# A change to a kernel

A Trainium2 kernel in Tile for eight cores. Each change is traced through the code before it is run; then its result is given, and at the end why.

## The inputs

From the reference program:

~~~python
kernel_name = 'mk_macaron_d1_jaxref_r4_c984bd'
~~~

The reference program's inputs, by name, type and shape, before any split over the cores:

~~~text
L0_attn_x: bfloat16 [16, 512, 256]
L0_attn_time_mix_k: bfloat16 [1, 1, 256]
L0_attn_time_mix_v: bfloat16 [1, 1, 256]
L0_attn_time_mix_r: bfloat16 [1, 1, 256]
L0_attn_time_decay: bfloat16 [16, 16]
L0_attn_time_first: bfloat16 [16, 16]
L0_attn_Wk: bfloat16 [256, 256]
L0_attn_Wv: bfloat16 [256, 256]
L0_attn_Wr: bfloat16 [256, 256]
L0_attn_Wo: bfloat16 [256, 256]
L0_attn_ln_g: bfloat16 [256]
L0_attn_ln_b: bfloat16 [256]
L0_ffn_gate_weight: bfloat16 [8, 256]
L0_ffn_w_gate: bfloat16 [8, 128, 256]
L0_ffn_w_up: bfloat16 [8, 128, 256]
L0_ffn_w_down: bfloat16 [8, 256, 128]
L0_ffn_ws_gate: bfloat16 [256, 256]
L0_ffn_ws_up: bfloat16 [256, 256]
L0_ffn_ws_down: bfloat16 [256, 256]
~~~

## The kernel

This version passes the check below.

~~~python
from collections import defaultdict
import concourse.bass as bass
import concourse.tile as tile
from concourse import mybir
from concourse.libnrt import PhysicalAddress, get_dma_mask_from_physical, logical_to_physical_core_id
BF = mybir.dt.bfloat16
F32 = mybir.dt.float32
ACT = mybir.ActivationFunctionType
ALU = mybir.AluOpType
PSUM = bass.MemoryType.PSUM
DRAM = bass.MemoryType.DRAM
EPS = 1e-5
def input_shard_spec():
    return {"L0_attn_x": (("core_a", "core_b", "hbm"), None, None)}
def chain(*gens):
    for g in gens:
        yield from g
def run(gen):
    for _ in gen:
        pass
def ahead(gen, n):
    for _ in range(n):
        next(gen)
def take(gen, n):
    for _ in range(n):
        yield next(gen)
def merge(a, b):
    live = [a, b]
    while live:
        for g in list(live):
            if next(g, live) is live:
                live.remove(g)
class Traced:
    def __init__(self, engine):
        self.engine, self.trace = engine, []
    def __getattr__(self, name):
        call = getattr(self.engine, name)
        if name == "dma_start" and self.engine.engine != mybir.EngineType.Pool:
            return call
        def traced(*args, **kw):
            self.trace.append(call(*args, **kw))
            return self.trace[-1]
        return traced
class Core:
    def __init__(self, nc):
        self.sync = nc.sync
        self.tensor, self.vector, self.scalar, self.gpsimd = (Traced(e) for e in (nc.tensor, nc.vector, nc.scalar, nc.gpsimd))
class Kern:
    def __init__(self, tc, ins, outs):
        self.tc, self.nc, self.ins, self.out = tc, Core(tc.nc), ins, outs[0]
        self.by_hand = False
    def run(self):
        tc = self.tc
        with (
            tc.tile_pool(name="const", bufs=1) as self.const,
            tc.tile_pool(name="act", bufs=1) as self.ap,
            tc.tile_pool(name="work", bufs=2) as self.wk,
            tc.tile_pool(name="small", bufs=4) as self.sm,
            tc.tile_pool(name="hid", bufs=10) as self.hid,
            tc.tile_pool(name="dram", bufs=2, space=DRAM) as self.dram,
            tc.tile_pool(name="ps_tr", bufs=1, space=PSUM) as self.ps_tr,
            tc.tile_pool(name="ps_at", bufs=2, space=PSUM) as self.ps_at,
            tc.tile_pool(name="ps_gu", bufs=4, space=PSUM) as self.ps_gu,
        ):
            self.body()
    def urgent(self, gen):
        while True:
            with self.tc.high_priority():
                if next(gen, self) is self:
                    return
            yield
    def behind(self, inst, target):
        if not self.by_hand:
            return
        self.after(inst, target)
    def after(self, inst, target):
        info = mybir.DependencyInfo(mybir.DependencyClass.NoSync, mybir.DependencyReason.SCHED_ONLY)
        self.tc.add_manual_dep(inst.ins, target.ins.name, info, reason="order")
    def placed(self, key, inst):
        self.mark[key] = inst
        if key in self.hold:
            self.behind(inst, self.hold.pop(key))
        return inst
    def wtr(self):
        return self.ps_at.tile([128, 512], F32, name="at")[:].bitcast(BF)
    def body(self):
        nc, tc, ap = self.nc, self.tc, self.ap
        self.mark, self.hold = defaultdict(lambda: None), {}
        self.dmas()
        xs = [[self.x[s][:, j] for j in range(4)] for s in range(2)]
        v = [[ap.tile([128, 256], F32, name=f"x1_{s}_{j}")[:] for j in range(4)] for s in range(2)]
        with tc.high_priority():
            self.gate_weights()
            self.lraw = self.raw_logits(0, self.ps_at.tile([128, 512], F32, name="at"))
            prep = self.ffn_prep(0, xs[0], first=True, parts=2)
            run(prep)
        self.late_loads()
        m = self.mark
        self.hold = {"1.st0": m["0.ve"], "1.st2": m["0.xn2"], "1.xn0": m["0.xTd"], "1.xn1": m["0.xTa"], "1.nb0": m["0.cT"], "0.hu": m["0.cT"], "0.gu110": m["0.cp"]}
        prep = self.ffn_prep(1, xs[1], first=True)
        merge(self.ffn_gu(0, on_pool=(), plan=[(ic, t0, 256) for t0 in (0, 256) for ic in range(2)] + [(ic, 0, 512) for ic in range(2, 10)]), take(prep, 5))
        with tc.high_priority():
            run(self.ffn_down(0, xs[0], v[0]))
        self.hold = {"logits": m["0.gu911"], "1.lraw": m["0.hv"]}
        run(self.urgent(prep))
        run(self.urgent(self.attn_weights()))
        with tc.tile_pool(name="late", bufs=1) as late:
            self.tail(late, xs, v)
    def tail(self, ap, xs, v):
        nc, tc = self.nc, self.tc
        every = [ap.tile([128, 8, 1024], BF, name="every_a")] + [ap.tile([128, 8, n], BF, name=f"every_b{i}") for i, n in enumerate((512, 256, 256))]
        mine = [ap.tile([128, 1024], BF, name="mine_a")] + [ap.tile([128, n], BF, name=f"mine_b{i}") for i, n in enumerate((512, 256, 256))]
        merge(self.urgent(self.attn(0, v[0])), chain(self.ffn_gu(1, on_pool=(), on_act=(1, 2, 3, 4, 5, 6, 7, 8)), self.ffn_down(1, xs[1], v[1])))
        m = self.mark
        for k in ("hu", "hv"):
            for j in range(4):
                self.behind(m[f"0.ao{j}"], m["1." + k])
        prep = self.ffn_prep(0, v[0], parts=2)
        with tc.high_priority():
            ahead(prep, 6)
        self.halves_order(0)
        for a, b in (("0.xTd0", "0.ve2"), ("1.y35", "0.tr1"), ("1.dn0", "0.xn0"), ("0.st2", "1.dn0"), ("1.dn1", "0.ve2"), ("1.dn2", "0.xn2"), ("1.dn3", "0.xn2")):
            self.behind(m[a], m[b])
        self.hold = {"1.st0": m["0.xTd"]}
        merge(prep, self.urgent(self.attn(1, v[1])))
        pow_a = m["1.pow"]
        prep = self.ffn_prep(1, v[1], parts=2, halves=True)
        with tc.high_priority():
            ahead(prep, 6)
        self.halves_order(1)
        nc.gpsimd.tensor_copy(every[0][:, 0, 0:2], self.xT[1][:, 0, 256:258])
        with tc.collective(replica_groups=[list(range(8))], shared_outs=[e[:] for e in every], sems=4) as cc:
            with tc.high_priority():
                ahead(prep, 6)
            merge(prep, chain(self.ffn_gu(0, plan=[(0, 0, 256), (1, 0, 256), (0, 256, 256), (1, 256, 256)] + [(ic, 0, 512) for ic in range(2, 10)], on_pool=(), on_act=(1, 2, 3, 4, 5, 6, 7, 8, 9)), self.ffn_down(0, v[0], [mine[0][:, j * 256:(j + 1) * 256] for j in range(4)])))
            self.arrange(0)
            self.send(cc, 0, every[0], mine[0])
            down = self.ffn_down(1, v[1], [mine[i][:, k * 256:(k + 1) * 256] for i, k in ((1, 0), (1, 1), (2, 0), (3, 0))])
            run(self.ffn_gu(1, on_pool=(), plan=[(ic, 0, 256) for ic in range(10)]))
            second = self.ffn_gu(1, on_pool=(), plan=[(ic, 256, 256) for ic in range(10)])
            ahead(second, 2)
            ahead(down, 2)
            self.arrange(1)
            self.send(cc, 1, every[1], mine[1])
            run(second)
            for i in (2, 3):
                ahead(down, 1)
                self.arrange(i)
                self.send(cc, i, every[i], mine[i])
            run(down)
            self.write(every, mine)
    def arrange(self, part):
        pass
    def halves_order(self, s):
        m = self.mark
        self.behind(m[f"{s}.ao2"], m[f"{s}.ve0"])
        self.behind(m[f"{s}.nb0"], m[f"{s}.ao3"])
        self.behind(m[f"{s}.st2"], m[f"{s}.xn0"])
    def write(self, every, mine):
        nc = self.nc
        ov = self.out[:, :, :].rearrange("(r s) (j p) c -> s j p r c", s=2, p=128)
        for arm in self.tc.SwitchCoreId([mybir.EngineType.SP], n=256):
            if arm.logical % 8 == 0:
                for i, (s, j0) in enumerate(((0, 0), (1, 0), (1, 2), (1, 3))):
                    n = mine[i].shape[1] // 256
                    nc.sync.dma_start(out=ov[s, j0:j0 + n, :, 0].rearrange("j p c -> p j c"), in_=mine[i][:].rearrange("p (j c) -> p j c", j=n))
                    for k in range(n):
                        nc.sync.dma_start(out=ov[s, j0 + k][:, 1:], in_=every[i][:, 1:, k * 256:(k + 1) * 256])
    def send(self, cc, i, dst, src):
        for arm in self.tc.SwitchCoreId([mybir.EngineType.Pool], n=256):
            r = arm.logical % 8
            base = arm.logical - r
            phys = [logical_to_physical_core_id(base + k, arm.node_id_4) for k in range(8)]
            if r:
                to = PhysicalAddress.from_phys(phys[0], node_id=arm.node_id_4)
                cc.remote_dma(dst[:, r], src[:], remote_sem=cc.sems[i], pid=to.pnc, routing_id=to.rid, dma_engine_mask=get_dma_mask_from_physical(phys[r], phys[0]))
            else:
                cc.wait_entry_barrier(synchronizes=[dst[:]])
                inc = sum(get_dma_mask_from_physical(p, phys[0]).bit_count() for p in phys[1:])
                cc.wait_inc(cc.sems[i], inc, acquire=[dst[:]])
    def dmas(self):
        nc, const, ins = self.nc, self.const, self.ins
        x = ins["L0_attn_x"]
        q, q2 = nc.sync, nc.scalar
        def transposed(name, src):
            rows, cols = src.shape
            t = const.tile([128, cols // 128, rows], BF, name=name)
            q.dma_start_transpose(out=t[:], in_=src)
            return t
        self.x = [const.tile([128, 4, 256], BF, name=f"x{s}") for s in range(2)]
        self.gn = const.tile([8, 256], BF, name="gate_nat")
        xj = [x[s].rearrange("(j p) c -> p j c", p=128) for s in range(2)]
        q.dma_start(out=self.x[0][:, 0:2], in_=xj[0][:, 0:2])
        q2.dma_start(out=self.x[0][:, 2:4], in_=xj[0][:, 2:4])
        q.dma_start(out=self.x[1][:, 0:2], in_=xj[1][:, 0:2])
        q2.dma_start(out=self.x[1][:, 2:4], in_=xj[1][:, 2:4])
        q2.dma_start(out=self.gn[:], in_=ins["L0_ffn_gate_weight"][:, :])
        self.gu = [[transposed("sg_T", ins["L0_ffn_ws_gate"][:, :])], [transposed("su_T", ins["L0_ffn_ws_up"][:, :])]]
        self.xr = [transposed("xr0", x[0])]
        for e in range(0, 8, 4):
            for w, n in enumerate(("w_gate", "w_up")):
                self.gu[w].append(transposed(f"{n}{e}_T", ins["L0_ffn_" + n][e:e + 4].rearrange("e i h -> (e i) h")))
        self.sdT = transposed("sd_T", ins["L0_ffn_ws_down"][:, :])
        self.consts()
        self.vec = const.tile([8, 256], BF, name="vec_nat")
        nc.gpsimd.memset(self.vec[:], 0.0)
        names = ["time_mix_k", "time_mix_v", "time_mix_r", "time_decay", "time_first", "ln_g", "ln_b"]
        for i, n in enumerate(names):
            v = ins["L0_attn_" + n]
            v = v.rearrange("a b c -> (a b) c") if len(v.shape) == 3 else (v[:, :].flatten() if len(v.shape) == 2 else v[:]).rearrange("(a c) -> a c", a=1)
            self.hold["0.pow"] = nc.gpsimd.dma_start(out=self.vec[i:i + 1, :], in_=v)
    def late_loads(self):
        nc, const, ins = self.nc, self.const, self.ins
        self.wdT = [const.tile([128, 1, 1024], BF, name=f"wd{i}_T") for i in range(2)]
        self.wa = const.tile([128, 4, 2, 256], BF, name="wa_T")
        xr1 = const.tile([128, 2, 512], BF, name="xr1")
        for i, t in enumerate(self.wdT):
            d = nc.sync.dma_start_transpose(out=t[:], in_=ins["L0_ffn_w_down"][i * 4:i * 4 + 4].rearrange("e h i -> (e h) i"))
            self.after(d, self.mark["0.cd"])
        self.after(self.mark["0.cb"], d)
        for t, src in [(xr1[:], ins["L0_attn_x"][1])] + [(self.wa[:, i], ins["L0_attn_" + n][:, :]) for i, n in enumerate(["Wk", "Wv", "Wr", "Wo"])]:
            self.after(nc.sync.dma_start_transpose(out=t, in_=src), self.mark["0.cb"])
        self.xr.append(xr1)
    def w_gu(self, w, ic, kc):
        t = self.gu[w][0 if ic < 2 else 1 + (ic - 2) // 4]
        e = ic if ic < 2 else (ic - 2) % 4
        return t[:, kc, e * 128:(e + 1) * 128]
    def w_down(self, ic):
        return self.sdT[:, ic] if ic < 2 else self.wdT[(ic - 2) // 4][:, 0, (ic - 2) % 4 * 256:(ic - 2) % 4 * 256 + 256]
    def consts(self):
        nc, const = self.nc, self.const
        self.ident = const.tile([128, 128], BF, name="ident")
        self.ones = const.tile([128, 128], BF, name="ones")
        nc.gpsimd.memset(self.ones[:], 1.0)
        nc.gpsimd.affine_select(out=self.ident[:], in_=self.ones[:], compare_op=ALU.is_equal, fill=0.0, base=0, pattern=[[-1, 128]], channel_multiplier=1)
        self.nhalf = const.tile([128, 8], F32, name="nhalf")
        nc.gpsimd.memset(self.nhalf[:], -0.5)
        self.avg = const.tile([128, 128], BF, name="avg")
        nc.gpsimd.memset(self.avg[:], 1.0 / 256)
        self.e = const.tile([128, 2], F32, name="euler")
        nc.gpsimd.memset(self.e[:], 2.718281828459045)
        warm = const.tile([128, 8], F32, name="warm")
        nc.scalar.activation(warm[:], self.nhalf[:], ACT.Silu)
        self.xT, self.cb, self.h = [None, None], [None, None], [None, None]
        self.busy = const.tile([128, 512], BF, name="busy")
        nc.vector.memset(self.busy[:], 0.0)
        self.spin(9)
    def spin(self, n, target=None):
        p = self.ps_gu.tile([128, 512], F32, name="gu")
        for _ in range(n):
            i = self.nc.tensor.matmul(p[:], self.busy[:, :128], self.busy[:], start=True, stop=True)
            if target:
                self.behind(i, target)
        return i
    def gate_weights(self):
        nc, const = self.nc, self.const
        self.gT = const.tile([128, 2, 8], BF, name="gT")
        pt = self.wtr()
        for kc in range(2):
            nc.tensor.transpose(pt[:, kc * 8:kc * 8 + 8], self.gn[:, kc * 128:(kc + 1) * 128], self.ident[:8, :8])
        nc.vector.tensor_copy(self.gT[:].rearrange("p a b -> p (a b)"), pt[:, :16])
        sp = self.ps_at.tile([128, 512], F32, name="at")
        for kc in range(2):
            nc.tensor.matmul(sp[:, :8], self.ones[:], self.gT[:, kc], start=kc == 0, stop=kc == 1)
        self.gsum = const.tile([128, 8], F32, name="gsum")
        nc.vector.tensor_copy(self.gsum[:], sp[:, :8])
    def attn_weights(self):
        nc, const, ident = self.nc, self.const, self.ident
        vT = self.vT = const.tile([128, 2, 8], F32, name="vT")
        pt = self.wtr()
        for kc in range(2):
            nc.tensor.transpose(pt[:, kc * 8:kc * 8 + 8], self.vec[:, kc * 128:(kc + 1) * 128], ident[:8, :8])
        nc.vector.tensor_copy(vT[:].rearrange("p a b -> p (a b)"), pt[:, :16])
        self.dec = const.tile([128, 2], F32, name="dec")
        nc.gpsimd.tensor_tensor(self.dec[:], self.e[:], vT[:, :, 3], ALU.pow)
        om = const.tile([128, 2, 3], F32, name="om")
        nc.vector.tensor_scalar(om[:], vT[:, :, 0:3], -1.0, 1.0, ALU.mult, ALU.add)
        wm = self.wm = const.tile([128, 3, 2, 2, 256], BF, name="wm")
        wo = self.wa[:, 3]
        wog = const.tile([128, 2, 256], BF, name="wog")
        for w in range(4):
            for kc in range(2):
                p = self.wa[:, w, kc]
                if w < 3:
                    self.behind(nc.gpsimd.tensor_scalar(wm[:, w, 0, kc], p, vT[:, kc, w:w + 1], None, ALU.mult), self.mark["0.hp6.256"])
                    i = nc.scalar.activation(wm[:, w, 1, kc], p, ACT.Copy, scale=om[:, kc, w:w + 1])
                else:
                    i = nc.scalar.activation(wog[:, kc], p, ACT.Copy, scale=vT[:, kc, 5:6])
                self.behind(i, self.mark["0.sg"])
            yield
        woT = self.woT = const.tile([128, 2, 256], BF, name="woT")
        mp = self.ps_at.tile([128, 512], F32, name="at")
        for kc in range(2):
            nc.tensor.matmul(mp[:, :256], self.avg[:], wog[:, kc], start=kc == 0, stop=kc == 1)
        for kc in range(2):
            nc.vector.tensor_tensor(woT[:, kc, :256], wog[:, kc], mp[:, :256], ALU.subtract)
        bb = const.tile([128, 2, 128], BF, name="bb")
        for kc in range(2):
            nc.vector.tensor_scalar(bb[:, kc], self.ones[:], vT[:, kc, 6:7], None, ALU.mult)
        bp = self.ps_at.tile([128, 512], F32, name="at")
        for kc in range(2):
            nc.tensor.matmul(bp[:, :256], bb[:, kc], wo[:, kc], start=kc == 0, stop=kc == 1)
        self.obias = const.tile([128, 256], F32, name="obias")
        nc.scalar.copy(self.obias[:], bp[:, :256])
    def rstd(self, s, var, n=4, rs=None):
        nc = self.nc
        ve = self.sm.tile([128, 4], F32, name=f"ve{s}")
        if rs is None:
            rs = self.sm.tile([128, 4], F32, name=f"rs{s}")
        self.placed(f"{s}.ve", nc.vector.tensor_scalar(ve[:, :n], var, 0.0, EPS, ALU.max, ALU.add))
        self.placed(f"{s}.pow", nc.gpsimd.tensor_tensor(rs[:, :n], ve[:, :n], self.nhalf[:, :n], ALU.pow))
        return rs
    def norm_T(self, s, xin, outs, parts=1):
        nc = self.nc
        n = 4 // parts
        mv = self.mv = self.sm.tile([128, 4, 2], F32, name=f"mv{s}")
        self.rs = self.sm.tile([128, 4], F32, name=f"rs{s}")
        for j0 in range(0, 4, n):
            for j in range(j0, j0 + n):
                st = self.sm.tile([128, 6], F32, name=f"st{s}")
                self.placed(f"{s}.st{j}", nc.vector.bn_stats(st[:], xin[j]))
                nc.vector.bn_aggr(mv[:, j], st[:])
                yield
            rs = self.rstd(s, mv[:, j0:j0 + n, 1], n, self.rs[:, j0:j0 + n])
            self.mark[f"{s}.ve{j0}"] = self.mark[f"{s}.ve"]
            nb = self.sm.tile([128, 4], F32, name=f"nb{s}")
            self.placed(f"{s}.nb{j0}", nc.vector.scalar_tensor_tensor(nb[:, :n], mv[:, j0:j0 + n, 0], -1.0, rs[:, :n], ALU.mult, ALU.mult))
            pt = [self.ps_tr.tile([128, 1024], BF, name=f"tr{s}"), self.wtr()]
            for i, j in enumerate(range(j0, j0 + n)):
                xn = self.wk.tile([128, 256], BF, name=f"xn{j}_{s}", bufs=1)
                if j % 2 == 0:
                    i0 = nc.vector.tensor_scalar(xn[:], xin[j], mv[:, j, 0:1], rs[:, i:i + 1], ALU.subtract, ALU.mult)
                else:
                    i0 = nc.scalar.activation(xn[:], xin[j], ACT.Identity, bias=nb[:, i:i + 1], scale=rs[:, i:i + 1])
                self.placed(f"{s}.xn{j}", i0)
                for kc in range(2):
                    self.placed(f"{s}.tr{j}", nc.tensor.transpose(pt[kc][:, i * 128:(i + 1) * 128], xn[:, kc * 128:(kc + 1) * 128], self.ident[:]))
            cols = slice(j0 * 128, (j0 + n) * 128)
            self.mark[f"{s}.xTd{j0}"] = self.placed(f"{s}.xTd", nc.vector.tensor_copy(outs[0][:, cols], pt[0][:, :n * 128]))
            self.placed(f"{s}.xTa", nc.scalar.copy(outs[1][:, cols], pt[1][:, :n * 128]))
            yield
    def ffn_prep(self, s, xin, first=False, parts=1, halves=False):
        xT = self.xT[s] = self.wk.tile([128, 2, 512], BF, name=f"xT{s}", bufs=1)
        yield from self.norm_T(s, xin, (xT[:, 0], xT[:, 1]), parts)
        mv, rs = self.mv, self.rs
        if halves:
            self.cb[s] = []
            for j0 in (0, 2):
                yield from self.router(s, xT, first, mv, rs, j0, 2)
        else:
            yield from self.router(s, xT, first, mv, rs)
    def logits(self, lgp, xT, j0=0, n=4):
        for j in range(j0, j0 + n):
            for kc in range(2):
                i = self.nc.tensor.matmul(lgp[:, (j - j0) * 8:(j - j0) * 8 + 8], xT[:, kc, j * 128:(j + 1) * 128], self.gT[:, kc], start=kc == 0, stop=kc == 1)
                if j + kc == j0:
                    self.placed("logits", i)
        self.mark["logits_end"] = i
    def raw_logits(self, s, lgp):
        nc = self.nc
        self.logits(lgp, self.xr[s])
        lraw = self.const.tile([128, 32], F32, name=f"lraw{s}")
        self.placed(f"{s}.lraw", nc.vector.tensor_copy(lraw[:], lgp[:, :32]))
        return lraw
    def router(self, s, xT, first, mv, rs, j0=0, n=4):
        nc, wk = self.nc, self.wk
        small = lambda nm, shape=[128, n, 8], dt=F32: self.sm.tile(shape, dt, name=f"{nm}_{s}_{n}", bufs=2)
        fl = lambda t: t[:].rearrange("p a b -> p (a b)")
        bc = lambda v: v.rearrange("p (j o) -> p j o", o=1).to_broadcast([128, n, 8])
        m = n * 8
        if first:
            lgp = self.lraw if s == 0 else self.raw_logits(s, self.ps_tr.tile([128, 512], F32, name=f"tr{s}"))
        else:
            lgp = self.ps_tr.tile([128, 512], F32, name=f"tr{s}") if n == 4 else self.ps_at.tile([128, 512], F32, name="at")
            self.logits(lgp, xT, j0, n)
        lz = small("lz")
        if first:
            ms, lg = small("ms"), small("lg")
            nc.vector.tensor_tensor(ms[:], self.gsum[:].rearrange("p (o e) -> p o e", o=1).to_broadcast([128, n, 8]), mv[:, :, 0:1].to_broadcast([128, n, 8]), ALU.mult)
            nc.vector.tensor_tensor(fl(lg), lgp[:, :m], fl(ms), ALU.subtract)
            nc.vector.scalar_tensor_tensor(lz[:], lg[:], 1e-30, bc(rs[:, :n]), ALU.add, ALU.mult)
        else:
            nc.vector.tensor_scalar(fl(lz), lgp[:, :m], 1e-30, None, ALU.add)
        yield
        sl, rl, mk, sc, cw = small("sl"), small("rl"), small("mk"), small("sc"), small("cw")
        t8, den, rd = small("t8"), small("den", [128, n]), small("rd", [128, n])
        nc.scalar.activation(fl(sl), fl(lz), ACT.Silu)
        for j in range(n):
            nc.vector.max(t8[:, j], lz[:, j])
        nc.vector.reciprocal(fl(rl), fl(lz))
        nc.vector.tensor_tensor(mk[:], lz[:], t8[:, :, 1:2].to_broadcast([128, n, 8]), ALU.is_ge)
        nc.vector.tensor_tensor(fl(mk), fl(mk), fl(rl), ALU.mult)
        yield
        nc.vector.tensor_tensor(fl(sc), fl(sl), fl(mk), ALU.mult)
        nc.vector.tensor_reduce(den[:], sc[:], mybir.AxisListType.X, ALU.add)
        nc.vector.tensor_scalar(den[:], den[:], 1e-20, None, ALU.add)
        nc.vector.reciprocal(rd[:], den[:])
        nc.vector.tensor_scalar(fl(cw), fl(sc), 2.5, None, ALU.mult)
        cb16 = small("cb16", [128, 8, n], BF)
        nc.vector.tensor_tensor(cb16[:].rearrange("p e j -> p j e"), cw[:], bc(rd[:]), ALU.mult)
        cp = self.ps_tr.tile([128, 1024], BF, name=f"tr{s}") if n == 4 else self.wtr()
        self.mark[f"{s}.cp"] = nc.tensor.transpose(cp[:m, :128], cb16[:].rearrange("p e j -> p (e j)"), self.ident[:])
        cT = self.cT = small("cT", [m, 128], BF)
        self.placed(f"{s}.cT", nc.vector.tensor_copy(cT[:], cp[:m, :128]))
        cd = self.dram.tile([m, 128], BF, name=f"cd{s}_{n}")
        self.mark[f"{s}.cd"] = nc.sync.dma_start(out=cd[:], in_=cT[:])
        if n < 4:
            c = wk.tile([128, 8, n * 128], BF, name=f"ch{j0}_{s}", bufs=1)
            nc.sync.dma_start(out=c[:].rearrange("p e t -> p (e t)"), in_=cd[:].rearrange("a b -> (a b)").partition_broadcast(128))
            self.cb[s].append(c)
            yield
            return
        cb = []
        for h in range(2):
            c = wk.tile([128, 4, 512], BF, name=f"cb{h}_{s}", bufs=1)
            self.mark[f"{s}.cb"] = nc.sync.dma_start(out=c[:].rearrange("p e t -> p (e t)"), in_=cd[h * 16:(h + 1) * 16].rearrange("a b -> (a b)").partition_broadcast(128))
            cb += [c[:, e] for e in range(4)]
        self.cb[s] = cb
        yield
    def ffn_gu(self, s, on_pool=(), on_act=(), plan=tuple((ic, 0, 512) for ic in range(10))):
        nc, wk = self.nc, self.wk
        xT = self.xT[s]
        if plan[0][1] == 0:
            self.h[s] = [self.hid.tile([128, 512], BF, name=f"hid{s}") for _ in range(10)]
        for ic, t0, n in plan:
            cols = slice(t0, t0 + n)
            g = self.ps_gu.tile([128, 512], F32, name="gu")
            u = self.ps_gu.tile([128, 512], F32, name="gu")[:] if n > 256 else g[:, 256:]
            for dst, w in ((g, 0), (u, 1)):
                for kc in range(2):
                    i = nc.tensor.matmul(dst[:, :n], self.w_gu(w, ic, kc), xT[:, kc, cols], start=kc == 0, stop=kc == 1)
                    self.placed(f"{s}.gu{ic}{w}{kc}", i)
            sg = wk.tile([128, 512], BF, name=f"sg{s}", bufs=3)
            self.mark[f"{s}.sg"] = nc.scalar.activation(sg[:, :n], g[:, :n], ACT.Silu)
            h = self.h[s][ic][:, cols]
            if ic in on_act:
                uc = wk.tile([128, 512], BF, name="uc", bufs=2)
                nc.scalar.copy(uc[:, :n], u[:, :n])
                u = uc
            self.placed(f"{s}.hu", nc.vector.tensor_tensor(h, u[:, :n], sg[:, :n], ALU.mult))
            if ic >= 2:
                cb = self.cb[s]
                c = cb[ic - 2][:, cols] if len(cb) == 8 else cb[t0 // 256][:, ic - 2]
                if ic in on_pool:
                    nc.gpsimd.tensor_tensor(h, h, c, ALU.mult)
                else:
                    self.placed(f"{s}.hv", nc.vector.tensor_tensor(h, h, c, ALU.mult))
            yield
    def ffn_down(self, s, xin, xout):
        nc = self.nc
        for j in range(4):
            y = self.ps_gu.tile([128, 512], F32, name="gu")
            for ic in range(10):
                self.mark[f"{s}.y{j}{ic}"] = nc.tensor.matmul(y[:, :256], self.h[s][ic][:, j * 128:(j + 1) * 128], self.w_down(ic), start=ic == 0, stop=ic == 9)
            self.placed(f"{s}.dn{j}", nc.vector.scalar_tensor_tensor(xout[j], y[:, :256], 0.5, xin[j], ALU.mult, ALU.add))
            yield
    def attn(self, s, xin):
        nc, wk, sm = self.nc, self.wk, self.sm
        one = lambda shape, dt, n: wk.tile(shape, dt, name=f"{n}_{s}", bufs=1)
        xp = one([128, 2, 514], BF, "xp")
        nc.gpsimd.memset(xp[:, :, 0:2], 0.0)
        yield from self.norm_T(s, xin, (xp[:, 0, 2:514], xp[:, 1, 2:514]))
        for j in range(4):
            nc.gpsimd.tensor_tensor(xin[j], xin[j], self.obias[:], ALU.add)
        o, o2 = [], []
        for dc in range(2):
            dd = slice(dc * 128, (dc + 1) * 128)
            proj = []
            for w in range(3):
                p = self.ps_at.tile([128, 512], F32, name="at")
                for kc in range(2):
                    for m in range(2):
                        nc.tensor.matmul(p[:], self.wm[:, w, m, kc, dd], xp[:, kc, 2 - m:514 - m], start=kc + m == 0, stop=kc + m == 2)
                if w == 1:
                    proj.append(p)
                    kv = one([128, 512], F32, f"kv{dc}")
                    nc.vector.tensor_tensor(kv[:], p[:], proj[0][:], ALU.mult)
                else:
                    c = one([128, 512], BF, f"pr{w}{dc}")
                    nc.scalar.copy(c[:], p[:])
                    proj.append(c)
            yield
            st, ts, t = (one([128, 512], BF, f"{n}{dc}") for n in ("state", "first", "tt"))
            nc.scalar.activation(ts[:], kv[:], ACT.Copy, scale=self.vT[:, dc, 4:5])
            nc.vector.tensor_tensor_scan(st[:], self.dec[:, dc:dc + 1].to_broadcast([128, 512]), kv[:], 0.0, ALU.mult, ALU.add)
            nc.vector.tensor_tensor(t[:], st[:], ts[:], ALU.add)
            oo, oq = one([128, 512], BF, f"o{dc}"), one([128, 512], BF, f"oq{dc}")
            nc.vector.tensor_tensor(oo[:], proj[2][:], t[:], ALU.mult)
            nc.scalar.activation(oq[:], oo[:], ACT.Square)
            o.append(oo)
            o2.append(oq)
            yield
        yield from self.urgent(self.attn_out(s, xin, o, o2))
    def attn_out(self, s, xin, o, o2):
        nc, sm = self.nc, self.sm
        sp = self.ps_tr.tile([128, 512], F32, name=f"tr{s}")
        for i, src in enumerate((o, o2)):
            for j in range(4):
                for kc in range(2):
                    nc.tensor.matmul(sp[:, i * 4 + j:i * 4 + j + 1], src[kc][:, j * 128:(j + 1) * 128], self.avg[:, :1], start=kc == 0, stop=kc == 1)
        mm, var = (sm.tile([128, 4], F32, name=f"{n}{s}") for n in ("mm", "var"))
        nc.scalar.activation(mm[:], sp[:, :4], ACT.Square)
        nc.vector.tensor_tensor(var[:], sp[:, 4:8], mm[:], ALU.subtract)
        rs = self.rstd(s, var[:])
        yield
        ys = [self.ps_at.tile([128, 512], F32, name="at") for _ in range(2)]
        y = [ys[j % 2][:, j // 2 * 256:j // 2 * 256 + 256] for j in range(4)]
        for j in range(4):
            for kc in range(2):
                nc.tensor.matmul(y[j], o[kc][:, j * 128:(j + 1) * 128], self.woT[:, kc], start=kc == 0, stop=kc == 1)
        yield
        for j in range(4):
            i = self.placed(f"{s}.ao{j}", nc.vector.scalar_tensor_tensor(xin[j], y[j], rs[:, j:j + 1], xin[j], ALU.mult, ALU.add))
            if j:
                self.behind(i, self.mark[f"{s}.ao{j - 1}"])
        yield
def kernel(tc, ins, outs):
    Kern(tc, ins, outs).run()
~~~

## The check

Each version is built for the chip and then run in the instruction-level simulator with its race detector on. The run must end, and the outputs must be finite and agree with the reference within bounds. A version can fail by a data race, a semaphore race, a deadlock, NaN or inf, wrong values, a read of memory that it has not written, or a refusal by the build. The simulator fills memory that was never written with NaN and refuses most reads of bytes that still belong to an earlier tile. Tile gives a tile its slot at its first write; tiles of one tag take their slots in the order in which the code first writes them, while other ready work may be reordered; a deadlock over slots is found when the kernel is built.

## Change 1, to the kernel above

~~~diff
--- before.py
+++ after.py
@@ -273,15 +273,15 @@
         nc.vector.tensor_copy(vT[:].rearrange("p a b -> p (a b)"), pt[:, :16])
         self.dec = const.tile([128, 2], F32, name="dec")
         nc.gpsimd.tensor_tensor(self.dec[:], self.e[:], vT[:, :, 3], ALU.pow)
-        om = const.tile([128, 2, 3], F32, name="om")
-        nc.vector.tensor_scalar(om[:], vT[:, :, 0:3], -1.0, 1.0, ALU.mult, ALU.add)
-        wm = self.wm = const.tile([128, 3, 2, 2, 256], BF, name="wm")
+        om = const.tile([128, 2, 2], F32, name="om")
+        nc.vector.tensor_scalar(om[:], vT[:, :, 0:2], -1.0, 1.0, ALU.mult, ALU.add)
+        wm = self.wm = const.tile([128, 2, 2, 2, 256], BF, name="wm")
         wo = self.wa[:, 3]
         wog = const.tile([128, 2, 256], BF, name="wog")
-        for w in range(4):
+        for w in (0, 1, 3):
             for kc in range(2):
                 p = self.wa[:, w, kc]
-                if w < 3:
+                if w < 2:
                     self.behind(nc.gpsimd.tensor_scalar(wm[:, w, 0, kc], p, vT[:, kc, w:w + 1], None, ALU.mult), self.mark["0.hp6.256"])
                     i = nc.scalar.activation(wm[:, w, 1, kc], p, ACT.Copy, scale=om[:, kc, w:w + 1])
                 else:
@@ -462,6 +462,12 @@
         yield from self.norm_T(s, xin, (xp[:, 0, 2:514], xp[:, 1, 2:514]))
         for j in range(4):
             nc.gpsimd.tensor_tensor(xin[j], xin[j], self.obias[:], ALU.add)
+        mix = []
+        for kc in range(2):
+            c = one([128, 512], BF, f"mix{kc}")
+            nc.gpsimd.tensor_tensor(c[:], xp[:, kc, 2:514], xp[:, kc, 1:513], ALU.subtract)
+            nc.gpsimd.scalar_tensor_tensor(c[:], c[:], self.vT[:, kc, 2:3], xp[:, kc, 1:513], ALU.mult, ALU.add)
+            mix.append(c)
         o, o2 = [], []
         for dc in range(2):
             dd = slice(dc * 128, (dc + 1) * 128)
@@ -469,6 +475,9 @@
             for w in range(3):
                 p = self.ps_at.tile([128, 512], F32, name="at")
                 for kc in range(2):
+                    if w == 2:
+                        nc.tensor.matmul(p[:], self.wa[:, w, kc, dd], mix[kc][:], start=kc == 0, stop=kc == 1)
+                        continue
                     for m in range(2):
                         nc.tensor.matmul(p[:], self.wm[:, w, m, kc, dd], xp[:, kc, 2 - m:514 - m], start=kc + m == 0, stop=kc + m == 2)
                 if w == 1:
~~~

### Trace

1. The diff, hunk by hunk.
 - `om` shrinks from [128, 2, 3] to [128, 2, 2], and its writer reads `vT[:, :, 0:2]`.
 - `wm` shrinks from [128, 3, 2, 2, 256] to [128, 2, 2, 2, 256] in the `const` pool.
 - The weight loop becomes `for w in (0, 1, 3)` with the branch `if w < 2`.
 - `attn` gains two `wk` tiles, `mix0_{s}` and `mix1_{s}`, each [128, 512] BF with `bufs=1`, written by two GpSimd instructions each.
 - The projection for `w == 2` becomes two matmuls from `self.wa[:, 2, kc, dd]` and `mix[kc]`, into the same `at` PSUM tile. No semaphore is named.

2. `om` and `wm` indices. The trips are w=0, w=1 and w=3. For w=0 and 1, `wm[:, w, 0, kc]`, `wm[:, w, 1, kc]` and `om[:, kc, w:w + 1]` use indices 0 and 1 of an axis of length 2. For w=3 the else branch writes `wog[:, kc]` with scale `vT[:, kc, 5:6]`, and `wo = self.wa[:, 3]` keeps its meaning. Does any remaining reader use `wm[:, 2]`? The only reader is the projection line, and for w=2 the `continue` skips it. All eight [128, 256] blocks of the new `wm` are written. In bounds.

3. Yield counts. `attn_weights` now yields three times instead of four. Its only consumer is `run(self.urgent(self.attn_weights()))`, which drains it, so nothing counts those yields. `attn` gains no yield: the new loop lies between the end of `norm_T` and the first projection, so both `merge` calls interleave as before. Manual dependencies: `behind` returns at once because `self.by_hand = False`, so the absent key `"0.hp6.256"` gives None and is never dereferenced.

4. The algebra. The old receptance was xp·(mr·W) + xs·((1−mr)·W), with xs the token before. In the old line m=0 reads `xp[:, kc, 2:514]` and m=1 reads `xp[:, kc, 1:513]`. The new code forms c = xp[2:514] − xp[1:513], then c·mr + xp[1:513]. That equals xp·mr + xs·(1−mr). Is mr index 2? In `names`, `time_mix_k`, `time_mix_v`, `time_mix_r` are 0, 1, 2, so `vT[:, kc, 2:3]` is right. Is `wa[:, 2]` Wr? The list is Wk, Wv, Wr, Wo, so index 2 is Wr. The per-channel factor lies on the partition, which is the contraction axis, as it did when it multiplied the rows of the weight.

5. Boundary token. Output column 0 reads `xp` columns 2 and 1. `nc.gpsimd.memset(xp[:, :, 0:2], 0.0)` writes column 1 for both kc. The last output, 511, reads columns 513 and 512, written by the copies into `xp[:, 0, 2:514]` and `xp[:, 1, 2:514]`: VectorE for kc=0, ScalarE for kc=1. With `parts=1`, `cols` is 0:512 and the whole range is covered. No byte of `xp` is read unwritten.

6. Ordering of the mix chain. The first GpSimd instruction writes `c`; the second reads it, and rewrites it in place, element for element. The Trainium skill (GPSIMD Engine Reference) warns that successive Pool instructions do not form a barrier between the Q7 cores. Here each core handles its own 16 partitions in both instructions, and `c` covers 128 partitions from 0 in both, so no core reads another's bytes. Tile also tracks the read-after-write on `c`. The cross-engine reads of `xp` and the matmul's read of `mix` are ordinary tile accesses for which Tile emits the waits. Closed.

7. Operand legality on GpSimd. All operands are SBUF: `xp` and `c` are BF, `vT` is F32 [128, 1]. No PSUM operand reaches this engine. `xp[:, kc, 1:513]` starts at an odd element, 2 bytes past a word for kc=0; kc=1 starts at element 515. The Trainium skill (SBUF) asks only for a multiple of the element size, and reports GpSimd reads so aligned as exact. Does the engine accept `scalar_tensor_tensor`? Every printed earlier call of that form is on `nc.vector`; the printed GpSimd compute calls are `tensor_tensor`, `tensor_scalar` with a pointer scalar, `memset`, `tensor_copy` and `affine_select`. The Trainium skill does not say whether GpSimd takes this form. Its ALU pieces, mult with an F32 pointer scalar and a two-input bf16 operation, are each present on this engine in the passing kernel, through different instructions. The point remains open as a build risk and is not shown to fail by any printed line.

8. Argument order of that call: out, in0, scalar, in1, op0, op1. It matches `nb`: (mean, −1.0, rs, mult, mult). So the result is (c mult mr) add xs, as step 4 needs.

9. The matmul. `self.wa[:, w, kc, dd]` has shape [128, 128] from a [128, 4, 2, 256] tile; `mix[kc][:]` is [128, 512]; both are BF. Output `p[:]` is 512 fp32, one bank. Trip kc=0 has start True, stop False; kc=1 has start False, stop True. For w=0 and 1 the trips are (0,0) start, (0,1), (1,0), (1,1) with kc+m=2 stop; unchanged. The group for w=2 opens with its own start, so the bank's written-bits are cleared before accumulation. `wa` sits in a `bufs=1` pool with one tile and is never replaced.

10. Slots. `at` is allocated in the same order and number: three per dc, with `bufs=2`. p for w=0 is released after kv, p for w=1 after kv, and p for w=2 after the ScalarE copy. The w=2 group now waits additionally on GpSimd. Can GpSimd in turn wait on that PSUM slot? The mix instructions need `xp`, `vT` and fresh `mix` slots only. The neighbouring GpSimd additions of `obias` need `xin`, earlier reads of `xin` by `norm_T`, and `obias`. None needs the projection. `attn` runs once per s, with tags `mix{kc}_0` and `mix{kc}_1`, so no `mix` slot is reused. No cycle.

11. Space. `mix` adds 4 × 1024 = 4096 bytes; `wm` gives back 2048. Net growth is about 2 KiB. A rough sum is const 38 KiB, act 8, work 84, hid 20, small about 10, late 36: about 196 KiB against the roughly 208 KiB usable. That leaves over 5 KiB. Fits.

12. Precision. The old path rounded the scaled weights to bf16 and accumulated two products in fp32. The new path rounds the difference and the mixture to bf16, with the unscaled weight. Each adds relative error near 2^-9 on normalized inputs of order one, comparable with the rounding removed. The result feeds `proj[2]`, itself rounded to BF. No cancellation is introduced that grows the error, since |c·mr + xs| keeps the scale of its terms for a mix factor of ordinary size.

13. Weighing. Indices, algebra, boundary columns, accumulation flags, slots and space all close. The riskiest new access is the in-place GpSimd `scalar_tensor_tensor` on `c`, closed for data by partition-local reading and Tile's tracking, and by the memset for column 1. The residual doubt is a refusal of that instruction on GpSimd by the build, which no line decides. The forecast is that the version passes.

Verdict before the run: it passes the check (chance of passing: 72 in 100).

### Result

The version was refused by the build.

~~~text
ValueError: I-724: Engine Pool is invalid for TensorScalarPtr instruction. Must be DVE. A scalar_tensor_tensor runs only on the Vector engine (DVE), and the compiler refuses the program. Use nc.vector.scalar_tensor_tensor
~~~

## Trying a fix

Step 7 raised this risk without settling it. I-724 names engine Pool, which is `nc.gpsimd`, and the scalar_tensor_tensor form; the only such Pool call is the second `mix` line, added by change 1. The repair tried here is to issue that same operation on `nc.vector`, leaving the subtraction on Pool.

~~~diff
--- before.py
+++ after.py
@@ -467,5 +467,5 @@
             c = one([128, 512], BF, f"mix{kc}")
             nc.gpsimd.tensor_tensor(c[:], xp[:, kc, 2:514], xp[:, kc, 1:513], ALU.subtract)
-            nc.gpsimd.scalar_tensor_tensor(c[:], c[:], self.vT[:, kc, 2:3], xp[:, kc, 1:513], ALU.mult, ALU.add)
+            nc.vector.scalar_tensor_tensor(c[:], c[:], self.vT[:, kc, 2:3], xp[:, kc, 1:513], ALU.mult, ALU.add)
             mix.append(c)
         o, o2 = [], []
~~~

The form then runs where `nb` and `ffn_down` already run it, with the same operands and result. The handover of `c` from Pool to VectorE is a tracked read-after-write, and Pool's subtraction waits for no projection, so no cycle forms. All operands start at partition 0. Space stays near 196 KiB against 208. What remains is the bf16 rounding of the difference and the mixture, or a later fault that the refusal hid; both look small. Chance of passing: 90 in 100.

The patched version passed the check.

The run confirms that the build accepts the fused form on `nc.vector` and that the outputs agree with the reference; it was not run on a chip. The patch cures the fault. The subtraction stays on Pool, but the multiply and add leave it and join VectorE's work. A Pool `tensor_scalar` followed by a Pool `tensor_tensor` add might keep all of it there, with one more bf16 rounding; no run tested that.

## Why change 1 failed

The message itself states the deciding rule: the instruction form and the engine together decide, and neither the shapes, the dtypes nor the values of the operands enter into it. Before the change, each `scalar_tensor_tensor` stood on `nc.vector`, and the receptance mix was folded into the weights by a Pool `tensor_scalar` and a ScalarE `activation`, so the forbidden pairing did not arise.

On a chip. The build refuses this version, so no program exists and nothing reaches a chip.

The trace in hindsight. Step 7 reached the exact line, asked "Does the engine accept `scalar_tensor_tensor`?", and left the point open because "Its ALU pieces, mult with an F32 pointer scalar and a two-input bf16 operation, are each present on this engine". Such pieces do not settle it, since the builder judges the whole instruction form for an engine. Step 13 then forecast a pass although its one unresolved point was a build refusal.

The printed code pointed the other way: `nb`, the `lz` line, `ffn_down` and `attn_out` all call `nc.vector.scalar_tensor_tensor`, and GpSimd gets only simpler forms. That is a strong hint, not proof, since the rule itself was first stated by the message.

Step 7's premise was also partly false: the only bf16 two-input GpSimd call in the kernel before the change, `nc.gpsimd.tensor_tensor(h, h, c, ALU.mult)`, is not reached because every `ffn_gu` call leaves `on_pool` empty, and the GpSimd `tensor_tensor` calls that do run there take F32 operands. The patched version does run such a call, the bf16 subtraction, and passes.

Step 10 is wrong that p for w=0 is released after `kv`: for w=0 the else branch copies p with `nc.scalar.copy(c[:], p[:])` and `kv` reads that copy, so the bank is free after the ScalarE copy. Its finding of no cycle does not depend on this, and the patched version, with the second mix instruction on VectorE, met no deadlock either.

Step 11's total of 196 KiB is rough, but its net growth, 4096 less 2048 bytes, recounts correctly. The patched version has the same tiles and fits. Its pass also bears out the indices, boundary columns and flags of steps 2, 5 and 9.

To carry over. When a change puts `scalar_tensor_tensor` on `nc.gpsimd`, expect the build to refuse it, since that form runs only on the Vector engine. The presence of its separate multiply and add on GpSimd does not make the fused form legal there.
